# A change to a kernel

A Trainium2 kernel in raw Bass. Each change is traced through the code before it is run; then its result is given, and at the end why.

## The inputs

From the reference program:

~~~python
kernel_name = 'mk_audio_tower_d1_tok_aud1d1024_r4_793f22'
~~~

The reference program's inputs, by name, type and shape:

~~~text
x: float32 [16, 4000]
L0_tok_W_h: float32 [512, 32]
L0_tok_b_h: float32 [512]
L0_tok_W_o: float32 [256, 512]
L0_tok_b_o: float32 [256]
L0_tok_W_r: float32 [256, 32]
L0_tok_b_r: float32 [256]
L0_attn_W_dq: float32 [256, 64]
L0_attn_W_uq: float32 [64, 256]
L0_attn_W_dkv: float32 [256, 64]
L0_attn_W_uk: float32 [64, 256]
L0_attn_W_uv: float32 [64, 256]
L0_attn_W_o: float32 [256, 256]
L0_ffn_router_w: float32 [256, 8]
L0_ffn_router_b: float32 [8]
L0_ffn_w1: float32 [8, 256, 1024]
L0_ffn_b1: float32 [8, 1024]
L0_ffn_w2: float32 [8, 1024, 256]
L0_ffn_b2: float32 [8, 256]
~~~

## The kernel

This version passes the check below. Parts that the changes do not touch are left out, as marked.

~~~python
from contextlib import ExitStack
import concourse.bass as bass
from concourse import mybir
F32 = mybir.dt.float32
F32R = mybir.dt.float32r
BF16 = mybir.dt.bfloat16
I32 = mybir.dt.int32
U32 = mybir.dt.uint32
ALU = mybir.AluOpType
ACT = mybir.ActivationFunctionType
AX = mybir.AxisListType
B, L = 16, 4000
PATCH = 16
S = L // PATCH
TT = S // 2
NT = B * S // TT
NTOK = B * S
D = 256
DC = D // 128
I = 512
IC = I // 128
H, DK = 16, 16
LOW = 64
NG = H // 4
E, F, TOPK = 8, 1024, 2
# ... lines 26 to 35 left out
PW = 272
W16 = NTILE + 2
def build(nc, x, W_h, b_h, tW_o, b_o, W_r, b_r, W_dq, W_uq, W_dkv, W_uk, W_uv, aW_o,
          router_w, router_b, w1, b1, w2, b2, out):
    assert NTILE % 2 == 0
    with ExitStack() as ctx:
        def sem(name):
            return ctx.enter_context(nc.semaphore(name))
        def sb(name, shape, dt, c=ctx):
            return c.enter_context(nc.sbuf_tensor(name, shape, dt))
        acc = nc.dram_tensor("acc", (NTOK + S, D), F32, kind="Internal").ap()
        rows = nc.dram_tensor("rows", (E * REGION + ROWS, PW), F32, kind="Internal").ap()
        ps = ctx.enter_context(nc.psum_tensor("ps", [128, 8, 512], F32))
# ... lines 49 to 53 left out
        count = sb("count", [128, E], F32)
# ... lines 55 to 59 left out
def tokenizer(env, ctx):
    nc, ps, ident, identb = env["nc"], env["ps"], env["ident"], env["identb"]
    x, W_h, b_h, tW_o, b_o, W_r, b_r = (env[k] for k in ("x", "W_h", "b_h", "tW_o", "b_o", "W_r", "b_r"))
    acc, w1, w2, b1, w1s, w2s, b1s = (env[k] for k in ("acc", "w1", "w2", "b1", "w1s", "w2s", "b1s"))
    sem = env["sem"]
    NJ = IC + DC
    with ExitStack() as own:
        def sb(name, shape, dt):
            return own.enter_context(nc.sbuf_tensor(name, shape, dt))
# ... lines 69 to 86 left out
        x_in, w_in, won_in, consts = sem("x_in"), sem("w_in"), sem("won_in"), sem("consts")
        id_zero, ident_ready = sem("id_zero"), sem("ident_ready")
        xst_ready, wst_ready = sem("xst_ready"), sem("wst_ready")
        xt_ps, wt_ps, won_ps, turned = sem("xt_ps"), sem("wt_ps"), sem("won_ps"), sem("turned")
        turned_act = sem("turned_act")
        zero_out, b1_in = sem("zero_out"), sem("b1_in")
# ... lines 93 to 102 left out
        with nc.Block() as block:
# ... lines 104 to 136 left out
            def _(dve):
# ... lines 138 to 155 left out
                for k in range(4):
                    dve.wait_ge(xt_ps, k + 1)
# ... lines 158 to 161 left out
            def _(pe):
# ... lines 163 to 176 left out
                for t in range(NT):
                    mm = pe.transpose(ps[0:KX, t // 8, :].bitcast(BF16)[:, (t % 8) * 128:(t % 8) * 128 + TT],
                                      xst[:, t, :], identb[0:TT, 0:TT])
                    if t % 8 == 7:
                        mm.then_inc(xt_ps, 1)
        hid_ps, hid_ready, hid_used = sem("hid_ps"), sem("hid_ready"), sem("hid_used")
        h_ps, h_ready = sem("h_ps"), sem("h_ready")
        h_stored = [sem(f"h_stored{u}") for u in range(2)]
        w_loaded = [sem(f"w_loaded{u}") for u in range(2)]
        w_high, w_low = sem("w_high"), sem("w_low")
        with nc.Block() as block:
# ... lines 188 to 212 left out
            def _(act):
                def pair(e, first):
                    for u in range(2):
# ... lines 216 to 221 left out
                        ws, c = (w1s, DC) if u == 0 else (w2s, FC)
# ... lines 223 to 225 left out
                with act.Fori(1, E) as e:
                    pair(e, False)
            @block.vector
            def _(dve):
                def pair(e, first):
# ... lines 231 to 236 left out
                    for u in range(2):
                        dve.wait_ge(w_high, 2 * e + u + 1)
                        ws, c = (w1s, DC) if u == 0 else (w2s, FC)
# ... lines 240 to 244 left out
                with dve.Fori(1, E) as e:
                    pair(e, False)
            @block.tensor
            def _(pe):
# ... lines 249 to 270 left out
                with pe.Fori(1, E) as e:
                    pair(e, False)
def attention(env):
    nc, ps, ident, identb, sem = env["nc"], env["ps"], env["ident"], env["identb"], env["sem"]
    W_dq, W_uq, W_dkv, W_uk, W_uv, aW_o = (env[k] for k in ("W_dq", "W_uq", "W_dkv", "W_uk", "W_uv", "aW_o"))
    router_w, router_b, acc, rows = (env[k] for k in ("router_w", "router_b", "acc", "rows"))
    count, region0 = env["count"], env["region0"]
    HALF = TT + 1
    BS = HALF + S
    MAXROW = 3 * DK
    BQ, BK, BSC, BST, BO_, BM = 0, 1, 2, 4, 6, 7
    LAST = B - 1
    with ExitStack() as own:
        def sb(name, shape, dt):
            return own.enter_context(nc.sbuf_tensor(name, shape, dt))
        wd = sb("wd", [128, DC, 2, 2, LOW], F32)
        wuh = [sb(f"wuh{k}", [128, H // 2, 2, 4, DK], F32R) for k in range(2)]
        wul = [sb(f"wul{k}", [128, H // 2, 2, 4, DK], F32R) for k in range(2)]
        wvh, wvl = sb("wvh", [128, D], F32R), sb("wvl", [128, D], F32R)
        wo = sb("wo", [128, DC, D], F32)
        rw = sb("rw", [128, DC, E], F32)
# ... lines 292 to 310 left out
        xn = sb("xn", [TT, 2, D], F32)
        xnt = sb("xnt", [128, DC, S], F32)
        cs = sb("cs", [128, 2, S], F32R)
        q_r, k_r = sb("q_r", [128, 2, S], F32R), sb("k_r", [128, 2, S], F32R)
# ... lines 315 to 321 stand in the diff
        p_all = sb("p", [128, 2, 4, BS], F32)
        p = p_all[0:TT]
        setup_part = p_all[:, :, :, :].rearrange("p a h n -> p (a h n)")
        wu = setup_part[:, 0:3 * D].rearrange("p (k n) -> p k n", n=D)
        crow = setup_part[0:1, 3 * D:3 * D + 512].rearrange("p (k n) -> p k n", n=128)
# ... lines 327 to 333 stand in the diff
        small = sb("small", [TT, 4, 2], F32)
        top = sb("top", [TT, 2, 8], F32)
        topi = sb("topi", [TT, 2, 8], U32)
        topf = sb("topf", [TT, 2, 2], F32)
# ... lines 338 to 342 left out
        bw_in, rb_in, ccol_in = sem("bw_in"), sem("rb_in"), sem("ccol_in")
        zeroed, consts_ready, crow_ready, weights_split = (
            sem("zeroed"), sem("consts_ready"), sem("crow_ready"), sem("weights_split"))
        with nc.Block() as block:
            @block.sync
            def _(sp):
                for c in range(DC):
# ... lines 350 to 364 left out
            def _(pool):
# ... lines 366 to 371 left out
                pool.memset(pay[:, :, :], 0.0)
# ... lines 373 to 382 left out
                pool.memset(v[:, :, :, DK:DK + 1], 1.0)
                pool.tensor_copy(iota_e[:, 0, :], iota_i[:, :])
                pool.tensor_copy(token[:, :], tok_i[:, :])
                pool.tensor_copy(region0[:, :], reg_i[:, :])
                pool.tensor_copy(count[:, :], reg_i[:, :])
# ... lines 388 to 393 stand in the diff
                dve.memset(wvl[:, :].bitcast(F32), 0.0)
                dve.drain()
                for a in range(2):
                    o = a * LOW
                    dve.memset(crow[:, 0, o + DK:o + 2 * DK], -1.0)
                    dve.memset(crow[:, 1, o + 2 * DK:o + 3 * DK], -1.0)
# ... lines 400 to 404 left out
                dve.wait_ge(bw_in, 16 * (4 * DC + 8))
                for k in range(2):
                    src = wu[:, k, :].rearrange("p (h a d) -> p h a d", a=2, d=DK)
# ... lines 408 to 418 left out
        q_ps, k_ps, q_round, k_round, q_split, k_split = (
            sem("q_ps"), sem("k_ps"), sem("q_round"), sem("k_round"), sem("q_split"), sem("k_split"))
        s_ps, max_read, max_rows, max_ps, q_aug = (
            sem("s_ps"), sem("max_read"), sem("max_rows"), sem("max_ps"), sem("q_aug"))
        st_ps, exp_done, pv_ps, o_read = sem("st_ps"), sem("exp_done"), sem("pv_ps"), sem("o_read")
        v_ps, v_ready, c_ps, c_round, c_split = sem("v_ps"), sem("v_ready"), sem("c_ps"), sem("c_round"), sem("c_split")
        turn_o_ps, o_normed, turn_n_ps, on_turned, ao_ps, h_done = (
            sem("turn_o_ps"), sem("o_normed"), sem("turn_n_ps"), sem("on_turned"), sem("ao_ps"), sem("h_done"))
        h_kept = sem("h_kept")
        ln1_var, ln1_rstd, xn_ready, xt_ps, xn_turned = (
            sem("ln1_var"), sem("ln1_rstd"), sem("xn_ready"), sem("xn_ps"), sem("xn_turned"))
        ln2_var, ln2_rstd, x2_ready, x2_ps, x2_turned = (
# ... lines 431 to 436 stand in the diff
        with nc.Block() as block:
            @block.sync
            def _(sp):
                def load_ln(b):
                    sp.dma_start(h_ln[:, :, :], seq_rows(b)).then_inc(ln_loaded, 16)
                def load_res(b, first):
                    if not first:
                        sp.wait_ge(h_kept, 16 * b)
                        sp.wait_ge(x2_ready, b)
                    sp.dma_start(h_new[:, :, :], seq_rows(b)).then_inc(res_loaded, 16)
                def keep(b):
                    sp.wait_ge(h_done, b + 1)
                    sp.dma_start(seq_rows(b), h_new[:, :, :]).then_inc(h_kept, 16)
                load_ln(0)
# ... lines 451 to 468 stand in the diff
                def exps(n, g, q):
                    act.wait_ge(st_ps, 2 * n + q + 1)
                    act.activation(p[:, g % 2, 2 * q:2 * q + 2, :], ps[0:TT, BST:BST + 2, 0:BS],
                                   ACT.Exp, scale=SCALE).then_inc(exp_done, 1)
# ... lines 473 to 479 left out
                def round_c(b):
                    act.wait_ge(c_ps, b + 1)
                    act.activation(c_r[:, :, :].rearrange("p a n -> p (a n)"), ps[:, BM, 0:2 * S],
                                   ACT.Copy).then_inc(c_round, 1)
                def copy_v(b, first):
                    act.wait_ge(v_ps, b + 1)
                    if not first:
                        act.wait_ge(pv_ps, NG * b)
                    act.copy(v[:, :, :, 0:DK], ps[0:TT, BM, :].rearrange("p (t h d) -> p t h d", t=2, d=DK)
                             ).then_inc(v_ready, 1)
                def copy_o(n, g):
                    act.wait_ge(pv_ps, n + 1)
                    act.copy(os_[:, g, :], ps[:, BO_, 0:S]).then_inc(o_read, 1)
                def copy_turned(ready, b, dst, done):
                    act.wait_ge(ready, b + 1)
                    act.copy(dst[:, :, :].rearrange("p c n -> p (c n)"), ps[:, BM, 0:2 * S]).then_inc(done, 1)
                def exp_logits(b):
                    act.wait_ge(lg_ready, b + 1)
                    act.activation(ex[:, :, :], lg[:, :, :], ACT.Exp).then_inc(lg_exp, 1)
                copy_turned(xt_ps, 0, xnt, xn_turned)
                round_c(0)
                copy_turned(xt_ps, 1, xnt, xn_turned)
                for m in range(3):
                    if m:
# ... lines 504 to 542 stand in the diff
            @block.gpsimd
            def _(pool):
                def power(var_ready, b, k, done):
                    pool.wait_ge(var_ready, b + 1)
                    pool.tensor_tensor(rstd[:, k, :], var_e[:, k, :], minus_half[:, :], ALU.pow).then_inc(done, 1)
                def scatter(b):
                    pool.wait_ge(ln1_rstd, 1)
                    pool.wait_ge(slots_ready, b + 1)
                    for t in range(2):
                        for k in range(2):
                            pool.indirect_dma_start(
                                out=rows[:, :], out_offset=bass.IndirectOffsetOnAxis(ap=slot[:, t, k:k + 1], axis=0),
                                in_=pay[:, t, :], in_offset=None).then_inc(scattered, 16)
# ... lines 556 to 565 stand in the diff
                scatter(LAST)
                pool.wait_ge(scattered, 64 * B)
            @block.vector
            def _(dve):
                def split(out, r, factor, src, done):
                    dve.scalar_tensor_tensor(out=out, in0=r, scalar=factor, in1=src,
                                             op0=ALU.mult, op1=ALU.add).then_inc(done, 1)
                def split_qk(m, g):
# ... lines 574 to 577 left out
                    split(ks[:, g, :, :].rearrange("p a n -> p (a n)"), k_r[:, :, :].rearrange("p a n -> p (a n)"),
                          s_k, ps[:, BK, 0:2 * S], k_split)
                def split_c(b):
                    dve.wait_ge(c_round, b + 1)
                    split(cs[:, :, :].rearrange("p a n -> p (a n)"), c_r[:, :, :].rearrange("p a n -> p (a n)"),
                          s_c, ps[:, BM, 0:2 * S], c_split)
                def maxima(m, q, first=False):
                    if q == 0 and not first:
                        dve.wait_ge(max_rows, m)
                    dve.wait_ge(s_ps, 2 * m + q + 1)
                    dve.tensor_reduce(mx[:, 0, 2 * q:2 * q + 2], ps[0:TT, BSC:BSC + 2, 0:HALF], AX.X, ALU.max)
                    dve.tensor_reduce(mx[:, 1, 2 * q:2 * q + 2], ps[0:TT, BSC:BSC + 2, HALF:BS], AX.X,
                                      ALU.max).then_inc(max_read, 1)
# ... lines 591 to 599 left out
                def augment(n, g):
                    dve.wait_ge(max_ps, n + 1)
                    o = qs[:, g, :, :].rearrange("p a n -> p (a n)")
                    dve.tensor_tensor(o, ps[:, BQ, 0:2 * S], o, ALU.add).then_inc(q_aug, 1)
                def norm_o(b, t):
                    dve.wait_ge(turn_o_ps, 2 * b + t + 1)
                    o = ps[0:TT, BM, :].rearrange("p (h c) -> p h c", c=32)
                    dve.reciprocal(rden[:, t, :], o[:, :, DK])
                    dve.drain()
                    dve.tensor_tensor(on[:, t, :].rearrange("p (h c) -> p h c", c=DK), o[:, :, 0:DK],
                                      rden[:, t, :].unsqueeze(2).broadcast_to([TT, H, DK]),
                                      ALU.mult).then_inc(o_normed, 1)
                def stats(h, k, done):
# ... lines 613 to 618 left out
                    dve.tensor_scalar(var_e[:, k, :], mv[:, k, :, 1], EPS, None, ALU.add).then_inc(done, 1)
# ... lines 620 to 628 left out
                def ln1_stats(b):
                    dve.wait_ge(ln_loaded, 16 * b + 16)
                    stats(h_ln, 0, ln1_var)
                def ln1_apply(b):
                    apply(h_ln, 0, ln1_rstd, b, lambda t: xn[:, t, :], xn_ready)
                def add_res(b, first):
                    dve.wait_ge(ao_ps, b + 1)
                    dve.wait_ge(res_loaded, 16 * b + 16)
                    if not first:
                        dve.wait_ge(h_kept, 16 * b)
                    dve.tensor_tensor(h_new[:, :, :].rearrange("p t d -> p (t d)"), ps[0:TT, BM, :],
# ... lines 640 to 646 stand in the diff
                def logits(b):
                    dve.wait_ge(lg_ps, b + 1)
                    dve.tensor_tensor(lg[:, :, :], ps[0:TT, BM, 0:2 * E].rearrange("p (t e) -> p t e", e=E),
                                      rb[:, :, :].broadcast_to([TT, 2, E]), ALU.add)
                    dve.drain()
                    dve.tensor_reduce(small[:, 0, :], lg[:, :, :], AX.X, ALU.max)
                    dve.drain()
                    dve.tensor_tensor(lg[:, :, :], lg[:, :, :],
                                      small[:, 0, :].unsqueeze(2).broadcast_to([TT, 2, E]), ALU.subtract
                                      ).then_inc(lg_ready, 1)
                def choose(b):
                    dve.wait_ge(lg_exp, b + 1)
                    dve.tensor_reduce(small[:, 1, :], ex[:, :, :], AX.X, ALU.add)
# ... lines 660 to 677 left out
                    dve.tensor_tensor(hotb[:, :, :], hot[:, 0, :, :], hot[:, 1, :, :], ALU.add).then_inc(hot_ready, 1)
                    dve.drain()
                    dve.tensor_tensor(pay[:, :, D:D + E], ex[:, :, :], hotb[:, :, :], ALU.mult)
                    dve.tensor_copy(pay[:, :, D + E], token[:, :])
                    dve.drain()
                    dve.tensor_scalar(token[:, :], token[:, :], float(S), None, ALU.add)
                def place(b):
                    dve.wait_ge(rank_ps, b + 1)
                    r = ps[0:TT, BM, 0:3 * E].rearrange("p (t e) -> p t e", e=E)
# ... lines 687 to 693 stand in the diff
                    for k in range(2):
                        dve.tensor_reduce(slotf[:, :, k:k + 1], hot[:, k, :, :], AX.X, ALU.add)
                    dve.drain()
                    dve.tensor_copy(slot[:, :, :], slotf[:, :, :]).then_inc(slots_ready, 1)
                for b in range(2):
                    ln1_stats(b)
                    if b:
                        dve.wait_ge(xt_ps, b)
                    ln1_apply(b)
                    if b == 0:
                        split_c(0)
                for m in range(3):
                    split_qk(m, m)
                    if m < 2:
                        for q in range(2):
                            maxima(m, q, m == 0)
# ... lines 710 to 758 stand in the diff
            @block.tensor
            def _(pe):
                def project(m, g):
# ... lines 762 to 777 left out
                def scores(m, g, q):
                    for a in range(2):
                        rr = slice(a * LOW, (a + 1) * LOW)
                        mm = masked(BSC + a, mask_q, [
                            (qs[rr, g, q, 0:TT], ks[rr, g, q, 0:HALF], ps[0:TT, BSC + a, 0:HALF]),
                            (qs[rr, g, q, TT:S], ks[rr, g, q, :], ps[0:TT, BSC + a, HALF:BS])])
                    mm.then_inc(s_ps, 1)
                def scores_t(n, g, q):
                    for a in range(2):
                        rr = slice(a * LOW, (a + 1) * LOW)
                        mm = masked(BST + a, mask_k, [
                            (ks[rr, g, q, 0:TT], qs[rr, g, q, :], ps[0:TT, BST + a, 0:S]),
                            (ks[rr, g, q, TT:S], qs[rr, g, q, S - HALF:S], ps[0:TT, BST + a, S:BS])])
                    mm.then_inc(st_ps, 1)
# ... lines 792 to 798 stand in the diff
                                       skip_group_check=True)
                    mm.then_inc(pv_ps, 1)
                def turn_max(n, g):
# ... lines 802 to 806 left out
                def values_of(b):
                    for t in range(2):
                        o = ps[0:TT, BM, t * D:(t + 1) * D]
# ... lines 810 to 813 left out
                def compress(b):
                    for k in range(2):
                        for c in range(DC):
                            mm = pe.matmul(ps[:, BM, k * S:(k + 1) * S],
                                           wd[:, c, k, :, :].rearrange("p r l -> p (r l)"), xnt[:, c, :],
                                           start=c == 0, stop=c == DC - 1)
                    mm.then_inc(c_ps, 1)
                def turn(src, done):
                    for c in range(DC):
                        for t in range(2):
                            mm = pe.transpose(ps[:, BM, c * S + t * TT:c * S + (t + 1) * TT],
                                              src[:, t, c * 128:(c + 1) * 128], ident[0:TT, 0:TT])
                    mm.then_inc(done, 1)
                def turn_o(t):
                    for g in range(NG):
                        mm = pe.transpose(ps[0:TT, BM, g * 128:(g + 1) * 128],
                                          os_[:, g, t * TT:(t + 1) * TT], ident[:, :])
                    mm.then_inc(turn_o_ps, 1)
                def out_proj():
                    for t in range(2):
                        for c in range(DC):
                            mm = pe.matmul(ps[0:TT, BM, t * D:(t + 1) * D], ont[:, c, t * TT:(t + 1) * TT],
                                           wo[:, c, :], start=c == 0, stop=c == DC - 1)
                    mm.then_inc(ao_ps, 1)
                def route_logits():
                    for t in range(2):
                        for c in range(DC):
                            mm = pe.matmul(ps[0:TT, BM, t * E:(t + 1) * E], x2t[:, c, t * TT:(t + 1) * TT],
                                           rw[:, c, :], start=c == 0, stop=c == DC - 1)
                    mm.then_inc(lg_ps, 1)
                def ranks():
                    o = [ps[0:TT if k < 2 else 128, BM, k * E:(k + 1) * E] for k in range(3)]
                    pe.matmul(o[0], below[:, :], hotb[:, 0, :], start=True, stop=True)
                    pe.matmul(o[1], below[:, :], hotb[:, 1, :], start=True, stop=False)
                    pe.matmul(o[1], ones[:, 0:TT], hotb[:, 0, :], start=False, stop=True)
                    pe.matmul(o[2], ones[:, :], hotb[:, 0, :], start=True, stop=False)
                    pe.matmul(o[2], ones[:, :], hotb[:, 1, :], start=False, stop=True).then_inc(rank_ps, 1)
                pe.wait_ge(xn_ready, 1)
                turn(xn, xt_ps)
                pe.wait_ge(xn_turned, 1)
                compress(0)
                pe.wait_ge(xn_ready, 2)
                pe.wait_ge(c_split, 1)
                turn(xn, xt_ps)
                for m in range(3):
                    if m:
                        pe.wait_ge(q_split, m)
                        pe.wait_ge(k_split, m)
                    project(m, m)
                    if m < 2:
                        pe.wait_ge(q_split, m + 1)
                        pe.wait_ge(k_split, m + 1)
                        for q in range(2):
                            if m or q:
                                pe.wait_ge(max_read, 2 * m + q)
                            scores(m, m, q)
                    if m == 0:
                        pe.wait_ge(max_rows, 1)
# ... lines 872 to 971 stand in the diff
                pe.wait_ge(lg_ready, B)
                pe.wait_ge(hot_ready, B)
                ranks()
def experts(env):
    nc, ps, ident, sem = env["nc"], env["ps"], env["ident"], env["sem"]
    acc, rows, out, b2 = (env[k] for k in ("acc", "rows", "out", "b2"))
    w1s, w2s, b1s, count, region0 = (env[k] for k in ("w1s", "w2s", "b1s", "count", "region0"))
    SPARE = E * REGION
    STEPS = NTOK // ROWS + 1
    with ExitStack() as own:
        def sb(name, shape, dt):
            return own.enter_context(nc.sbuf_tensor(name, shape, dt))
# ... lines 984 to 1009 left out
        base_ready, pads_ready, padded, spare_out, b2_in = (
            sem("base_ready"), sem("pads_ready"), sem("padded"), sem("spare_out"), sem("b2_in"))
        with nc.Block() as block:
# ... lines 1013 to 1037 left out
            def _(dve):
# ... lines 1039 to 1047 left out
                dve.tensor_scalar(pad_f[:, :], count[:, :], part[:, 0:1], None, ALU.add)
                dve.tensor_scalar(padding[:, D + E:D + E + 1], part[:, :], float(NTOK), None, ALU.add)
# ... lines 1050 to 1053 left out
                tt(used[:, :], count[0:1, :], region0[0:1, :], ALU.subtract)
                tt(over[:, :, :], used[:, :].unsqueeze(2).broadcast_to([1, E, STEPS]),
                   step[:, :, :].broadcast_to([1, E, STEPS]), ALU.is_gt)
                dve.tensor_reduce(need[:, :], over[:, :, :], AX.X, ALU.add)
                dve.drain()
                src = need
                for k, shift in enumerate((1, 2, 4)):
                    dst = ends[k % 2]
                    dve.tensor_copy(dst[:, 0:shift], src[:, 0:shift])
                    tt(dst[:, shift:E], src[:, shift:E], src[:, 0:E - shift], ALU.add)
                    src = dst
                last = src
                tt(begin[:, :], last[:, :], need[:, :], ALU.subtract)
                dve.scalar_tensor_tensor(out=base[:, :], in0=begin[:, :], scalar=-float(ROWS), in1=region0[0:1, :],
                                         op0=ALU.mult, op1=ALU.add)
# ... lines 1069 to 1071 left out
                tt(work[:, :, :], tile[:, :, :].broadcast_to(wide), last[:, :].unsqueeze(1).broadcast_to(wide), ALU.is_lt)
                tt(mine[:, :, :], mine[:, :, :], work[:, :, :], ALU.mult)
                tt(work[:, :, :], mine[:, :, :], expert[:, :, :].broadcast_to(wide), ALU.mult)
                dve.tensor_reduce(exp_f[:, :], work[:, :, :], AX.X, ALU.add)
# ... lines 1076 to 1092 left out
        pay = [sb(f"tile_in{u}", [128, PW], F32) for u in range(2)]
# ... lines 1094 to 1100 left out
        rows_in = [sem(f"rows_in{u}") for u in range(2)]
        xt_ps, x_high, x_split, meta_read = sem("rt_ps"), sem("x_high"), sem("x_split"), sem("meta_read")
        h_ps, h_act, h_high, h_split = sem("f1_ps"), sem("h_act"), sem("h_high"), sem("h_split")
        y_ps, y_ready, y_added = sem("y_ps"), sem("y_ready"), sem("y_added")
        out_done = sem("out_done")
        BT, BH, BY = 0, 1, 5
        HB = FC // 2
        with nc.Block() as block:
            @block.sync
            def _(sp):
                def load(i, u):
                    r = sp.value_load(table[0:1, 0, bass.ds(i, 1)], min_val=0, max_val=SPARE)
                    sp.dma_start(pay[u][:, :], rows[bass.ds(r, ROWS), :]).then_inc(rows_in[u], 16)
                load(0, 0)
                load(1, 1)
                with sp.Fori(0, NTILE // 2 - 1) as k:
                    for u in range(2):
                        sp.wait_ge(xt_ps, 2 * k + u + 1)
# ... lines 1119 to 1126 left out
            def _(act):
                def high_x(i, u):
                    act.wait_ge(xt_ps, i + 1)
# ... lines 1130 to 1159 left out
            def _(dve):
# ... lines 1161 to 1164 left out
                def meta(i, u):
# ... lines 1166 to 1168 left out
                    dve.tensor_copy(tokf[u][:, :], pay[u][:, D + E:D + E + 1]).then_inc(meta_read, 1)
# ... lines 1170 to 1211 left out
            def _(pool):
                def add(i, u, first):
# ... lines 1214 to 1218 left out
                    pool.indirect_dma_start(
                        out=acc[:, :], out_offset=bass.IndirectOffsetOnAxis(ap=target[:, :], axis=0),
                        in_=yt[u][:, :], in_offset=None, compute_op=ALU.add).then_inc(y_added, 16)
# ... lines 1222 to 1227 left out
            def _(pe):
                def turn(i, u):
                    pe.wait_ge(rows_in[u], 8 * i + 16 - 8 * u)
                    for c in range(DC):
                        mm = pe.transpose(ps[:, BT, c * ROWS:(c + 1) * ROWS], pay[u][:, c * 128:(c + 1) * 128],
                                          ident[:, :])
                    mm.then_inc(xt_ps, 1)
# ... lines 1235 to 1295 left out
~~~

## The check

Each version is built for the chip and then run in the instruction-level simulator with its race detector on. The run must end, and the outputs must be finite and agree with the reference within bounds. A version can fail by a data race, a semaphore race, a deadlock, NaN or inf, wrong values, a read of memory that it has not written, or a refusal by the build. The simulator fills memory that was never written with NaN and refuses most reads of bytes that still belong to an earlier tile.

## Change 1, to the kernel above

~~~diff
--- before.py
+++ after.py
@@ -315,7 +315,7 @@
         c_r = q_r
         qs = sb("qs", [128, NG, 2, S], F32R)
         ks = sb("ks", [128, NG, 2, S], F32R)
-        v = sb("v", [TT, 2, H, 32], F32)
+        v = sb("v", [TT, 2, H, DK + 1], F32)
         mx = sb("mx", [TT, 2, 4], F32)
         mxh = sb("mxh", [TT, 2, 4], F32R)
         mxt = sb("mxt", [TT, 2, 2, 2, LOW], F32)
@@ -327,7 +327,8 @@
         os_ = sb("os", [128, NG, S], F32)
         rden = sb("rden", [TT, 2, H], F32)
         on = xn
-        ont = x2t = xnt
+        ont = xnt
+        x2t = sb("x2t", [128, DC, S], F32)
         pay = sb("pay", [TT, 2, PW], F32)
         lg = sb("lg", [TT, 2, E], F32)
         ex = sb("ex", [TT, 2, E], F32)
@@ -388,6 +389,7 @@
                 pool.drain()
             @block.vector
             def _(dve):
+                dve.memset(ps[:, BO_, 0:S], 0.0)
                 dve.memset(crow[:, :, :], 0.0)
                 for w in (*wuh, *wul):
                     dve.memset(w[:, :, :, :, :].bitcast(F32), 0.0)
@@ -431,6 +433,7 @@
             sem("ln2_var"), sem("ln2_rstd"), sem("x2_ready"), sem("x2_ps"), sem("x2_turned"))
         lg_ps, lg_ready, lg_exp, hot_ready, rank_ps, slots_ready = (
             sem("lg_ps"), sem("lg_ready"), sem("lg_exp"), sem("hot_ready"), sem("rank_ps"), sem("slots_ready"))
+        rank_read = sem("rank_read")
         ln_loaded, res_loaded, scattered = sem("ln_loaded"), sem("res_loaded"), sem("scattered")
         def seq_rows(b):
             return acc[bass.ds(b * S, S), :].rearrange("(t p) d -> p t d", p=TT)
@@ -451,18 +454,20 @@
                 load_res(0, True)
                 sp.wait_ge(xn_ready, 1)
                 load_ln(1)
-                def body(b, first, last):
-                    if not last:
-                        sp.wait_ge(xn_ready, b + 2)
-                        load_ln(b + 2)
-                    if not first:
-                        keep(b - 1)
-                        load_res(b, False)
-                body(0, True, False)
-                with sp.Fori(1, LAST) as b:
-                    body(b, False, False)
-                body(LAST, False, True)
-                keep(LAST)
+                sp.wait_ge(xn_ready, 2)
+                load_ln(2)
+                def ahead(b):
+                    sp.wait_ge(xn_ready, b + 2)
+                    load_ln(b + 2)
+                ahead(1)
+                keep(0)
+                with sp.Fori(2, LAST) as b:
+                    ahead(b)
+                    load_res(b - 1, False)
+                    keep(b - 1)
+                for b in (LAST - 1, LAST):
+                    load_res(b, False)
+                    keep(b)
                 sp.wait_ge(h_kept, 16 * B)
             @block.scalar
             def _(act):
@@ -504,39 +509,44 @@
                         act.wait_ge(q_split, m)
                         act.wait_ge(k_split, m)
                     round_qk(m, m)
-                def body(b, first, last):
+                def body(b, before, last):
+                    back1, back2 = before > 0, before > 1
                     for d in range(NG):
                         n = NG * b + d
-                        if not (first and d < 2):
+                        if d == 2:
+                            if back1:
+                                act.wait_ge(turn_o_ps, 2 * b)
+                            copy_o(n - 2, 0)
+                        if back1 or d >= 2:
                             act.wait_ge(pv_ps, n - 1)
                         exps(n, d, 0)
                         if not (last and d > 0):
                             act.wait_ge(q_split, n + 3)
                             act.wait_ge(k_split, n + 3)
                             round_qk(n + 3, (d + 3) % NG)
+                        if d == 0 and back2:
+                            copy_turned(x2_ps, b - 2, x2t, x2_turned)
+                        if d == 1 and back2:
+                            exp_logits(b - 2)
+                        if d == 2 and back1:
+                            copy_turned(turn_n_ps, b - 1, ont, on_turned)
+                        if d == 0 and back1 or d > 1:
+                            copy_o(n - 1, (d - 1) % NG)
                         if d == 0:
-                            copy_v(b, first)
+                            copy_v(b, not back1)
                         exps(n, d, 1)
-                        if not (first and d == 0):
-                            if d > 0 and not first:
-                                act.wait_ge(turn_o_ps, 2 * b)
-                            copy_o(n - 1, (d - 1) % NG)
                         if d == 0 and not last:
-                            act.wait_ge(c_split, b + 1)
                             round_c(b + 1)
-                        if not first:
-                            if d == 1:
-                                copy_turned(turn_n_ps, b - 1, ont, on_turned)
-                            if d == 3:
-                                copy_turned(x2_ps, b - 1, x2t, x2_turned)
-                                exp_logits(b - 1)
                         if d == 3 and not last:
                             copy_turned(xt_ps, b + 2, xnt, xn_turned)
-                body(0, True, False)
-                with act.Fori(1, LAST) as b:
-                    body(b, False, False)
-                body(LAST, False, True)
+                for b in range(3):
+                    body(b, b, False)
+                with act.Fori(3, LAST) as b:
+                    body(b, 3, False)
+                body(LAST, 3, True)
+                copy_turned(x2_ps, LAST - 1, x2t, x2_turned)
                 copy_o(NG * B - 1, NG - 1)
+                exp_logits(LAST - 1)
                 copy_turned(turn_n_ps, LAST, ont, on_turned)
                 copy_turned(x2_ps, LAST, x2t, x2_turned)
                 exp_logits(LAST)
@@ -556,10 +566,13 @@
                 power(ln1_var, 0, 0, ln1_rstd)
                 power(ln1_var, 1, 0, ln1_rstd)
                 power(ln1_var, 2, 0, ln1_rstd)
-                with pool.Fori(1, LAST) as b:
+                power(ln1_var, 3, 0, ln1_rstd)
+                power(ln2_var, 0, 1, ln2_rstd)
+                with pool.Fori(2, LAST) as b:
+                    power(ln1_var, b + 2, 0, ln1_rstd)
+                    scatter(b - 2)
                     power(ln2_var, b - 1, 1, ln2_rstd)
-                    power(ln1_var, b + 2, 0, ln1_rstd)
-                    scatter(b - 1)
+                scatter(LAST - 2)
                 power(ln2_var, LAST - 1, 1, ln2_rstd)
                 scatter(LAST - 1)
                 power(ln2_var, LAST, 1, ln2_rstd)
@@ -640,7 +653,7 @@
                                       h_new[:, :, :].rearrange("p t d -> p (t d)"), ALU.add).then_inc(h_done, 1)
                     dve.drain()
                     stats(h_new, 1, ln2_var)
-                def ln2_apply(b, first):
+                def ln2_apply(b, first=False):
                     if not first:
                         dve.wait_ge(scattered, 64 * b)
                     apply(h_new, 1, ln2_rstd, b, lambda t: pay[:, t, 0:D], x2_ready)
@@ -687,7 +700,7 @@
                     dve.tensor_tensor(rank[:, :, :], r[:, 0:2, :],
                                       count[0:TT, :].unsqueeze(1).broadcast_to([TT, 2, E]), ALU.add)
                     dve.drain()
-                    dve.tensor_tensor(count[:, :], count[:, :], ps[:, BM, 2 * E:3 * E], ALU.add)
+                    dve.tensor_tensor(count[:, :], count[:, :], ps[:, BM, 2 * E:3 * E], ALU.add).then_inc(rank_read, 1)
                     for k in range(2):
                         dve.tensor_tensor(hot[:, k, :, :], hot[:, k, :, :], rank[:, :, :], ALU.mult)
                     dve.drain()
@@ -710,49 +723,60 @@
                         rows_of_max(m)
                     if m == 0:
                         augment(0, 0)
-                def body(b, first, last):
+                def body(b, before, last):
+                    back1, back2 = before > 0, before > 1
                     for d in range(NG):
                         n = NG * b + d
+                        more = not (last and d > 1)
+                        if d == 0 and back2:
+                            ln2_apply(b - 2, before == 2)
+                        if d == 2 and back1:
+                            norm_o(b - 1, 1)
+                        if d == 3 and not last:
+                            if back1:
+                                dve.wait_ge(turn_n_ps, b)
+                            else:
+                                dve.wait_ge(xt_ps, 2)
+                            ln1_apply(b + 2)
+                        if more:
+                            maxima(n + 2, 0)
+                        if d == 1 and back2:
+                            logits(b - 2)
+                        if d == 2 and back2:
+                            place(b - 2)
                         if not (last and d > 0):
-                            if not (first and d == 0):
+                            if back1 or d > 0:
                                 dve.wait_ge(st_ps, 2 * n)
                             split_qk(n + 3, (d + 3) % NG)
-                        more = not (last and d > 1)
+                        if d == 1 and back1:
+                            norm_o(b - 1, 0)
                         if more:
-                            maxima(n + 2, 0)
+                            maxima(n + 2, 1)
                         if not (last and d == 3):
                             augment(n + 1, (d + 1) % NG)
                         if more:
-                            maxima(n + 2, 1)
                             rows_of_max(n + 2)
                         if d == 0 and not last:
                             split_c(b + 1)
-                        if not first:
-                            if d == 0:
-                                norm_o(b - 1, 0)
-                            if d == 1:
-                                norm_o(b - 1, 1)
-                            if d == 2:
-                                add_res(b - 1, False)
-                        if d == 2 and not last:
+                        if d == 1 and back2:
+                            choose(b - 2)
+                        if d == 1 and not last:
                             ln1_stats(b + 2)
-                        if d == 2 and not first:
-                            ln2_apply(b - 1, False)
-                        if d == 2 and not last:
-                            dve.wait_ge(xt_ps, b + 2)
-                            ln1_apply(b + 2)
-                        if d == 3 and not first:
-                            logits(b - 1)
-                            choose(b - 1)
-                            place(b - 1)
-                body(0, True, False)
-                with dve.Fori(1, LAST) as b:
-                    body(b, False, False)
-                body(LAST, False, True)
+                        if d == 3 and back1:
+                            add_res(b - 1, not back2)
+                for b in range(3):
+                    body(b, b, False)
+                with dve.Fori(3, LAST) as b:
+                    body(b, 3, False)
+                body(LAST, 3, True)
+                ln2_apply(LAST - 1)
+                logits(LAST - 1)
                 norm_o(LAST, 0)
                 norm_o(LAST, 1)
+                choose(LAST - 1)
+                place(LAST - 1)
                 add_res(LAST, False)
-                ln2_apply(LAST, False)
+                ln2_apply(LAST)
                 logits(LAST)
                 choose(LAST)
                 place(LAST)
@@ -792,7 +816,7 @@
                 def values(n, g):
                     for j in range(4):
                         h = 4 * g + j
-                        o = ps[32 * j:32 * j + 32, BO_, 0:S]
+                        o = ps[32 * j:32 * j + DK + 1, BO_, 0:S]
                         pe.matmul(o, v[:, 0, h, :], p[:, g % 2, j, 0:S], start=True, stop=False,
                                   skip_group_check=True)
                         mm = pe.matmul(o[:, S - HALF:S], v[:, 1, h, :], p[:, g % 2, j, S:BS], start=False, stop=True,
@@ -872,100 +896,111 @@
                         turn_max(0, 0)
                         pe.wait_ge(max_ps, 1)
                         pe.wait_ge(q_aug, 1)
-                def body(b, first, last):
+                def body(b, before, last):
+                    back1, back2 = before > 0, before > 1
                     for d in range(NG):
                         n = NG * b + d
                         proj, ahead, turned = not (last and d > 0), not (last and d > 1), not (last and d == 3)
+                        if ahead:
+                            pe.wait_ge(k_split, n + 3)
+                            pe.wait_ge(max_read, 2 * n + 4)
+                            scores(n + 2, (d + 2) % NG, 0)
+                        if d == 1 and back2:
+                            pe.wait_ge(c_split, B if last else b + 2)
+                            route_logits()
+                        if d == 2 and back2:
+                            pe.wait_ge(o_normed, 2 * b)
+                            pe.wait_ge(hot_ready, b - 1)
+                            ranks()
                         pe.wait_ge(q_aug, n + 1)
-                        if not (first and d == 0):
+                        if back1 or d > 0:
                             pe.wait_ge(exp_done, 2 * n)
                         scores_t(n, d, 0)
                         if proj:
                             pe.wait_ge(c_split, b + 1 if d == 0 else b + 2)
                             pe.wait_ge(k_split, n + 3)
                             project(n + 3, (d + 3) % NG)
+                        if d == 0:
+                            pe.wait_ge(xn_turned, b + 2)
+                        if d == 0 and back2:
+                            pe.wait_ge(x2_ready, b - 1)
+                            turn(pay, x2_ps)
+                        if d == 1 and back1:
+                            pe.wait_ge(o_read, NG * b)
+                            if back2:
+                                pe.wait_ge(lg_ready, b - 1)
+                            else:
+                                pe.wait_ge(c_split, b + 2)
+                            turn_o(0)
+                        if d == 2 and back1:
+                            if back2:
+                                pe.wait_ge(rank_read, b - 1)
+                            else:
+                                pe.wait_ge(o_normed, 2 * b)
+                            turn(on, turn_n_ps)
                         if ahead:
-                            pe.wait_ge(k_split, n + 3)
-                            pe.wait_ge(max_read, 2 * n + 4)
-                            scores(n + 2, (d + 2) % NG, 0)
-                        if not (first and d == 0):
+                            pe.wait_ge(max_read, 2 * n + 5)
+                            scores(n + 2, (d + 2) % NG, 1)
+                        if back1 or d > 0:
                             if d == 1:
                                 pe.wait_ge(v_ready, b + 1)
-                            if not (first and d == 1):
+                            if back1 or d > 1:
                                 pe.wait_ge(o_read, n - 1)
                             values(n - 1, (d - 1) % NG)
                         if d == 0:
-                            if first:
-                                pe.wait_ge(xn_turned, 2)
+                            if back2:
+                                pe.wait_ge(x2_turned, b - 1)
                             values_of(b)
-                        pe.wait_ge(exp_done, 2 * n + 1)
-                        scores_t(n, d, 1)
                         if turned:
                             pe.wait_ge(max_rows, n + 2)
                             if proj:
                                 pe.wait_ge(q_split, n + 4)
                             turn_max(n + 1, (d + 1) % NG)
+                        pe.wait_ge(exp_done, 2 * n + 1)
+                        scores_t(n, d, 1)
                         if d == 0 and not last:
                             pe.wait_ge(v_ready, b + 1)
-                            pe.wait_ge(xn_turned, b + 2)
                             compress(b + 1)
-                        if ahead:
-                            pe.wait_ge(max_read, 2 * n + 5)
-                            scores(n + 2, (d + 2) % NG, 1)
-                        if not first:
-                            if d == 0:
-                                pe.wait_ge(o_read, NG * b)
-                                if last:
-                                    pe.wait_ge(v_ready, b + 1)
-                                else:
-                                    pe.wait_ge(c_split, b + 2)
-                                turn_o(0)
-                            if d == 1:
-                                pe.wait_ge(o_normed, 2 * b - 1)
-                                turn_o(1)
-                                pe.wait_ge(o_normed, 2 * b)
-                                turn(on, turn_n_ps)
-                            if d == 2:
-                                pe.wait_ge(on_turned, b)
-                                out_proj()
-                            if d == 3:
-                                pe.wait_ge(x2_ready, b)
-                                turn(pay, x2_ps)
-                                pe.wait_ge(x2_turned, b)
-                                route_logits()
+                        if d == 1 and back1:
+                            pe.wait_ge(o_normed, 2 * b - 1)
+                            turn_o(1)
+                        if d == 2 and back1:
+                            pe.wait_ge(on_turned, b)
+                            out_proj()
                         if d == 3 and not last:
-                            if first:
+                            if back1:
+                                pe.wait_ge(h_done, b)
+                            else:
                                 pe.wait_ge(c_split, b + 2)
-                            else:
-                                pe.wait_ge(lg_ready, b)
                             pe.wait_ge(xn_ready, b + 3)
                             turn(xn, xt_ps)
-                        if d == 3 and not first:
-                            if not last:
-                                pe.wait_ge(xn_turned, b + 3)
-                            else:
-                                pe.wait_ge(lg_ready, b)
-                            pe.wait_ge(hot_ready, b)
-                            ranks()
-                            pe.wait_ge(slots_ready, b)
-                        elif d == 3:
-                            pe.wait_ge(xn_turned, b + 3)
-                body(0, True, False)
-                with pe.Fori(1, LAST) as b:
-                    body(b, False, False)
-                body(LAST, False, True)
+                for b in range(3):
+                    body(b, b, False)
+                with pe.Fori(3, LAST) as b:
+                    body(b, 3, False)
+                body(LAST, 3, True)
+                pe.wait_ge(x2_ready, LAST)
+                pe.wait_ge(h_done, LAST)
+                turn(pay, x2_ps)
                 pe.wait_ge(exp_done, 2 * NG * B)
                 pe.wait_ge(o_read, NG * B - 1)
                 values(NG * B - 1, NG - 1)
                 pe.wait_ge(o_read, NG * B)
+                pe.wait_ge(x2_turned, LAST)
+                route_logits()
+                pe.wait_ge(lg_ready, LAST)
                 turn_o(0)
                 pe.wait_ge(o_normed, 2 * B - 1)
                 turn_o(1)
                 pe.wait_ge(o_normed, 2 * B)
+                pe.wait_ge(hot_ready, LAST)
+                ranks()
+                pe.wait_ge(rank_read, LAST)
                 turn(on, turn_n_ps)
                 pe.wait_ge(on_turned, B)
                 out_proj()
                 pe.wait_ge(x2_ready, B)
+                pe.wait_ge(h_done, B)
                 turn(pay, x2_ps)
                 pe.wait_ge(x2_turned, B)
                 route_logits()
~~~

### Trace

1. The diff in order.
   - `v` narrows from 32 to `DK + 1` = 17 columns. `x2t` gets its own 2000-byte buffer, apart from `ont = xnt`.
   - DVE gains `memset(ps[:, BO_, 0:S], 0.0)` in the setup block, on bank 6.
   - A semaphore `rank_read` is added.
   - SP's order of `load_ln`, `load_res` and `keep` changes, touching `h_ln`, `h_new` and `acc`.
   - ACT's order of copies changes, and the `c_split` wait before `round_c` goes.
   - Pool's order of `power` and `scatter` changes.
   - `place` increments `rank_read`.
   - DVE's body now does `ln2_apply` and the router work two sequences behind.
   - `values` writes 17 partitions per head.
   - PE's body and tail are reordered. Bank `BM` = 7 gets a new chain of users.

2. `v` and bank 6. `values` writes `ps[32 * j:32 * j + DK + 1, BO_, 0:S]`, while `copy_o` reads all 128 partitions. Are rows 17 to 31 of each quadrant ever written? The new memset covers them in an earlier Block, and matmul data writes reach only the named partitions, so they stay 0. By the PSUM page of the Trainium skill, `start=True` clears bits and not data. `v[:, :, :, 0:DK]` comes from `copy_v`, and column `DK` from the Pool memset. VectorE may write fp32 PSUM. SBUF grows by 2000 - 1920 = 80 bytes per partition. Closed.

3. SP. Loop trip b=2: `ahead(2)` waits `xn_ready` 4, given by `ln1_apply(3)` in DVE body 1, d=3. `load_res(1)` waits `h_kept` 16 and `x2_ready` 1, given by `ln2_apply(0)` in body 2, d=0. `keep(1)` waits `h_done` 2, given by `add_res(1)` in body 2, d=3. Trip 14 loads sequence 16, which lies in the S spare rows of `acc`. The tail handles 14 and 15. No cycle appears.

4. Pool. Four LN1 powers precede the loop, enough for `ln1_apply(3)` in body 1. `power(ln2_var, 0, ...)` serves `ln2_apply(0)` in body 2. Trip b=2 does LN1 power 4, whose stats come in body 2 d=1. It then does `scatter(0)`, with `slots_ready` 1 from body 2 d=2, and LN2 power 1 from body 2 d=3. `ln2_apply(b - 2)` waits `scattered` 64*(b-2), covering scatters 0 to b-3, so `pay` is free. Closed.

5. ACT's group copies. Body b does `copy_o(4b-1)` at d=0, `copy_o(4b)` and `copy_o(4b+1)` at d=2, and `copy_o(4b+2)` at d=3. PE at d=2 runs `values(4b+1)` on `o_read` 4b+1, given by the first d=2 copy. That copy waits `turn_o_ps` 2b from the end of PE's d=1. The overwrite of `os_[:, 0]` is thus ordered after both turns. No deadlock.

6. The removed `c_split` wait. `c_r = q_r`, so can `round_c(b+1)` overwrite `q_r` before `split_qk(4b+3)` has read it? `round_c` waits `c_ps`, and `compress` follows PE's `wait_ge(q_split, n + 4)` at d=0, which is that split. In the other direction, `project(4b+4)` waits `c_split` b+2, and its result must exist before it can be rounded. `split_c` also follows `project(4b+3)` through `c_ps`, so `cs` is safe. Closed.

7. DVE against PE for b≥2. At d=1 PE issues scores q0, `route_logits`, scores_t, project, `turn_o(0)`, scores q1. DVE follows with maxima q0, `logits`, `split_qk`, `norm_o(.., 0)`, maxima q1. At d=2 PE runs scores q0, waits `o_normed` 2b and `hot_ready` b-1, then `ranks`. DVE has done `choose` at the end of d=1, then does `norm_o(.., 1)`, maxima q0 and `place`. The orders match.

8. Bank 7 in a middle body, b=5.
   - d=0: `xn_turned` 7, turn(pay), `x2_turned` 4, `values_of(5)`, `v_ready` 6, `compress(6)`.
   - d=1: `c_split` 7, `route_logits`, `lg_ready` 4, `turn_o(0)`, `o_normed` 9, `turn_o(1)`.
   - d=2: `o_normed` 10, `ranks`, `rank_read` 4, turn(on), `on_turned` 5, `out_proj`.
   - d=3: `h_done` 5, turn(xn).

   Each writer waits for the previous tenant's reader. `rank_read` is attached to the later of the two PSUM reads in `place`. Bodies 0 and 1 use `c_split` b+2 or `o_normed` 2b where a link is absent, and these close too.

9. Bank 7 in the last body, b=15, where `compress` is skipped (`if d == 0 and not last`). At d=0 the last tenant is `values_of(15)`, read by ACT: `act.copy(v[:, :, :, 0:DK], ps[0:TT, BM, :]...)`, signalling `v_ready` 16. The next writer is d=1's `route_logits`, into `ps[0:TT, BM, 0:16]`, behind `pe.wait_ge(c_split, B if last else b + 2)`. With `last` this is `c_split` ≥ 16, which `split_c(15)` gave in body 14. It says nothing about `copy_v(15)`.

10. Does any other wait before that `route_logits` imply `copy_v(15)`? After `values_of(15)`, with n=60, PE waits:
   - `max_rows` 62 and `q_split` 64: `rows_of_max(61)`, already issued in body 14, and `split_qk(63)`. The latter needs ACT's `round_qk(63)`, which stands before `copy_v` in ACT's d=0.
   - `exp_done` 121: `exps(60, 0)`, also before `copy_v`. The exp after `copy_v` is `exps(60, 1)`, giving 122.
   - At d=1, n=61: `k_split` 64, the same split, and `max_read` 126, which is `maxima(62, 1)` in DVE's d=0. That depends on PE scores, not on ACT's copy.

   `exp_done` 122 is awaited only before `scores_t(61, ..)`, after `route_logits`. `v_ready` 16 is awaited only at `values(60, ..)`, later still. The earlier `x2_turned` 14 precedes `values_of`. The old code held `pe.wait_ge(v_ready, b + 1)` for `last` before the next bank-7 writer, and that wait went with the removed block.

11. So ScalarE's read of bank 7, columns 0 to 511, and TensorE's write of columns 0 to 15 on the same partitions have no happens-before path. The PSUM page also names two engines in one bank and quadrant as a collision. The bodies of `masked` and `rows_of_max` are left out; the printed waits around them show no dependence on `v_ready`.

12. The tail. turn(pay) waits `x2_ready` 15 and `h_done` 15, `route_logits` waits `x2_turned` 15, `turn_o(0)` waits `lg_ready` 15 and `o_read` 64, `ranks` waits `o_normed` 32, turn(on) waits `rank_read` 15. ACT copies `x2t` before `copy_o(63)`, and PE issues turn(pay) before `values(63)`. This part closes.

13. Weighing. No space, operand or deadlock fault was found, and bodies 0 to 14 chain bank 7 correctly. In body 15 the wait on `c_split` 16 is stale, leaving `copy_v(15)` unordered with `route_logits` on every schedule. A race detector should meet this before any value is compared. The forecast is a data race in PSUM bank 7.

Verdict before the run: it fails with a data race (chance of passing: 7 in 100).

### Result

The version failed with a data race.

~~~text
PsumBankConflict: PSUM bank conflict (core 0): Activation READ(ps) and the earlier PE WRITE(ps) both use PSUM bank 7, partitions 0-31, and nothing orders them: the earlier instruction is PE instruction #3599 and engine Activation is only synchronized with PE instructions through #3581.
Prior Instruction I-3270 :  PE Matmult out=[dt.float32@ps_set+3584:[[4096, 125], [1, 8]]] in=[dt.float32@rw_set+8:[[16, 128], [1, 8]], dt.float32@x2t_set+250:[[500, 128], [1, 125]]] start_tensor_calc=False stop_tensor_calc=True tile_size=(128, 128) tile_position=(0, 0) 
Current Instruction I-1009 : ACT TensorCopy wait:S[pv_ps]>=60 out=[dt.float32@v_set:[[544, 125], [17, 32], [1, 16]]] in=[dt.float32@ps_set+3584:[[4096, 125], [1, 512]]]  update:S[v_ready]++1
~~~

## Trying a fix

Steps 9 to 11 found it. PE #3599 (I-3270) is `route_logits` reading `x2t` and `rw`; I-1009 is `copy_v(15)`, updating `v_ready`, on bank 7. The last body needs `v_ready` 16 there, because `c_split` 16 predates `values_of(15)`.

~~~diff
--- before.py
+++ after.py
@@ -907,5 +907,8 @@
                             scores(n + 2, (d + 2) % NG, 0)
                         if d == 1 and back2:
-                            pe.wait_ge(c_split, B if last else b + 2)
+                            if last:
+                                pe.wait_ge(v_ready, b + 1)
+                            else:
+                                pe.wait_ge(c_split, b + 2)
                             route_logits()
                         if d == 2 and back2:
~~~

`v_ready` 16 comes from `copy_v(15)`, the last reader of bank 7 before this `route_logits`. `copy_v(15)` needs `v_ps` 16 and `pv_ps` 60, both issued by PE at d=0, so no cycle arises. `c_split` 16 is still awaited before `project(63)`. Bodies 2 to 14 keep their wait, and the tail's bank 7 chain closes on a recount. The remaining risk is a second fault in the tail or in left-out lines. Chance of passing: 88 in 100.

The patched version passed the check.

The run confirms that `v_ready` 16 in the last body closes the reported conflict, and that the tail meets no second fault in the simulator; the patched version was not run on a chip. The patch cures the fault and adds only the order that bank 7 needs, so no part of the change is given up. The same wait could stand right after `values_of(b)` under `last`, but would hold later d=0 work too.

## Why change 1 failed

A write over a previous tenant's bytes in PSUM must be ordered after that tenant's reader, and a count already reached before that tenant was written orders nothing after it. Before the change, `turn_o(0)` had `v_ready` for `last` and `c_split` b+2 otherwise. The rule comes from the PSUM page of the Trainium skill: two engines must not touch one bank and quadrant at once. That page reports an error and mostly wrong data for colliding reads, so a chip is exposed too (this kernel on a chip: not run).

The trace in hindsight. The trace's forecast of a data race in PSUM bank 7 was right. Step 9 decided it by noticing that the last body skips `compress`, and step 10 ruled out the other printed waits before `route_logits`; its counts recount correctly. Step 11 left a doubt over the left-out bodies of `masked` and `rows_of_max`, which the message settles, since it finds no order between the two accesses. The first run reported only this pair and left the orders in step 12, and the last instances of those in steps 4 and 5, open; the patched version ran to its end and passed the check, which agrees with them.

To carry over. When users of a shared PSUM bank are reordered in a peeled software pipeline, recheck in the last body that each writer is still ordered after the previous reader, by its own wait or an earlier one, since a skipped stage can leave the awaited count already met.
